# A change to a kernel

A Trainium2 kernel in raw Bass. Each change is traced through the code before it is run; then its result is given, and at the end why.

## The inputs

From the reference program:

~~~python
kernel_name = 'mk_prb_d1_jaxref_r4_4bfa24'
~~~

The reference program's inputs, by name, type and shape:

~~~text
L0_attn_x: float32 [8, 1024, 256]
L0_attn_norm_w: float32 [256]
L0_attn_Win: float32 [256, 512]
L0_attn_b_in: float32 [512]
L0_attn_conv_w: float32 [512, 1, 4]
L0_attn_conv_b: float32 [512]
L0_attn_A: float32 [512, 16, 16]
L0_attn_Bm: float32 [512, 16, 1]
L0_attn_Cm: float32 [512, 1, 16]
L0_attn_Wout: float32 [512, 256]
L0_attn_b_out: float32 [256]
L0_ffn_centroids: float32 [16, 256]
L0_ffn_expert_biases: float32 [16]
L0_ffn_Wr: float32 [16, 256, 256]
L0_ffn_br: float32 [16, 256]
L0_ffn_Ws: float32 [2, 256, 256]
L0_ffn_bs: float32 [2, 256]
~~~

## The kernel

This version passes the check below. Parts that the changes do not touch are left out, as marked.

~~~python
import numpy as np
import concourse.bass as bass
from concourse import mybir
from contextlib import ExitStack
F32 = mybir.dt.float32
U32 = mybir.dt.uint32
I32 = mybir.dt.int32
ALU = mybir.AluOpType
ACT = mybir.ActivationFunctionType
AX = mybir.AxisListType
P = 128
BATCH, SEQ, D = 8, 1024, 256
DIN, NST, TAPS = 512, 16, 4
NE, NSH, TOPK = 16, 2, 2
NTOK = BATCH * SEQ
NT = NTOK // P
NCH = SEQ // P
KD = D // P
KI = DIN // P
CG = P // NST
NG = DIN // CG
GB = 4
NB = NG // GB
CB = CG * GB
HALO = TAPS - 1
NX = TOPK * NT + NE
REG = NTOK + P
LEVELS = 7
TROWS = 2 * P - 1
def at(i):
    return slice(i, i + 1) if isinstance(i, int) else bass.ds(i, 1)
def wait_apart(eng, sem, value, passed):
    eng.wait_ge(sem, value)
    eng.sem_inc(passed, 1)
def phase1(nc, t, U, route, partial, rows):
    ctx = ExitStack()
    with ctx:
        def sb(name, shape, dt=F32):
            return ctx.enter_context(nc.sbuf_tensor(name, shape, dt))
        def pb(name, shape, dt=F32):
            return ctx.enter_context(nc.psum_tensor(name, shape, dt))
        def sem(name):
            return ctx.enter_context(nc.semaphore(name))
        POS, TOPV, TAB = route
# ... lines 45 to 56 left out
        ident = sb("ident", [P, P])
        before = sb("before", [P, P])
# ... lines 59 to 66 left out
        zero = sb("zero1", [P, D])
# ... lines 68 to 92 left out
        mask = sb("mask", [P, 2, NE])
# ... lines 94 to 113 left out
        psX = pb("psX", [P, 2 * KD, P])
# ... lines 115 to 117 left out
        psK = pb("psRank", [P, 512])
        psT = pb("psGT", [P, 512])
        psS = pb("psS", [P, 512])
        s_passed = sem("p1_waits_passed")
        s_const = sem("p1_const_loaded")
        s_w = sem("p1_weights_loaded")
        s_prep = sem("p1_weights_prepared")
        s_x = [sem(f"p1_x_loaded{q}") for q in range(2)]
# ... lines 126 to 133 left out
        s_psX = sem("p1_transposed")
        s_XT = sem("p1_XT")
# ... lines 136 to 155 left out
        s_st = [sem(f"p1_partial_stored{r}") for r in range(R)]
# ... lines 157 to 162 left out
        NCONST = 14
        GSTEPS = 8
        block = ctx.enter_context(nc.Block())
        @block.sync
        def _(sp):
            def load(p, c):
                i = R * p + c
                if not isinstance(i, int) or i >= 2:
                    wait_apart(sp, s_r0, i - 1, s_passed)
                sp.dma_start(X[:, c % 2, :], t["x"][bass.ts(i, P), :]).then_inc(s_x[c % 2], 16)
            def store(p, c):
                i = R * p + c
                wait_apart(sp, s_acc, i + 1, s_passed)
                sp.dma_start(partial[bass.ts(i, P), :], acc[:, c % R, :]).then_inc(s_st[c % R], 16)
# ... lines 177 to 201 left out
        def _(pool):
# ... lines 203 to 253 left out
        def _(act):
            act.wait_ge(s_const, 16 * NCONST)
            def turned(p, c):
                i, q = R * p + c, c % 2
                act.wait_ge(s_psX, i + 1)
                nc.scalar.activation(XT[:, q, :, :], psX[:], ACT.Copy).then_inc(s_XT, 1)
# ... lines 260 to 263 left out
            def step(p, c, first=False, last=False):
# ... lines 265 to 290 left out
        def _(pe):
            pe.wait_ge(s_const, 16 * NCONST)
            pe.wait_ge(s_prep, 1)
            def transposes(p, c):
# ... lines 295 to 298 left out
                for j in range(2 * KD):
                    src = XN[:, r, :] if j < KD else HN[:, q, :]
# ... lines 301 to 318 left out
            def turn(p, c):
                i, q = R * p + c, c % 2
                pe.wait_ge(s_conv, 16 * (i + 1))
                if not isinstance(i, int) or i >= 1:
                    pe.wait_ge(s_U, i)
                for j in range(KI):
                    last = nc.tensor.transpose(psV[:, j, :], vT[:, q, j, :], ident[:])
                last.then_inc(s_psV, 1)
# ... lines 327 to 344 left out
            def step(p, c, first=False, last=False):
                project(p, c)
                if not first:
                    routed(p, c - 1)
                    shared(p, c - 1)
                if not last:
                    transposes(p, c + 1)
                turn(p, c)
# ... lines 353 to 364 left out
        def _(dve):
# ... lines 366 to 433 left out
            def conv(p, c, taps, last=False):
# ... lines 435 to 439 left out
                for k in taps:
                    for j in range(KI):
                        src, w = uT[:, q, j, k:k + P], convw[:, j, k:k + 1]
# ... lines 443 to 451 left out
            def places(p, c):
# ... lines 453 to 459 left out
                for k in range(TOPK):
                    last = nc.vector.scalar_tensor_tensor(spare_out[:, k, :], iota[:], idxf[:, q, k:k + 1], place[:, q, :],
# ... lines 462 to 472 left out
            def step(p, c, first=False, last=False):
# ... lines 474 to 498 left out
            nc.vector.tensor_scalar(tail[:], nxt[:, z, :], down[:], None, ALU.add).then_inc(s_tab, 1)
# ... lines 500 to 527 left out
            done(nc.vector.tensor_scalar(own_[:, 1, :], own_[:, 0, :], float(NE - 1), float(D), ALU.min, ALU.mult))
            done(nc.vector.tensor_copy(TAB[:, 0, :], own_[:, 2, :]))
            done(nc.vector.tensor_copy(TAB[:, 1, :], own_[:, 1, :]))
            done(nc.vector.tensor_tensor(shift[:, 0, :], ends[:, a, :], used[:, 2, :], ALU.subtract))
            nc.vector.tensor_scalar(shift[:, 0, :], shift[:, 0, :], float(P), None, ALU.mult)
            done(nc.vector.tensor_scalar(shift[:, 1, :], iota[:], float(REG), None, ALU.mult))
            done(nc.vector.tensor_tensor(shift[:, 0, :], shift[:, 0, :], shift[:, 1, :], ALU.subtract))
            for k in range(TOPK):
                done(nc.vector.tensor_tensor(hit[:], IDX[:, :, k:k + 1].to_broadcast([P, NT, NE]),
                                             iota[:].unsqueeze(1).to_broadcast([P, NT, NE]), ALU.is_equal))
                done(nc.vector.tensor_tensor(hit[:], hit[:], shift[:, 0, :].unsqueeze(1).to_broadcast([P, NT, NE]), ALU.mult))
# ... lines 539 to 545 stand in the diff
            return ctx.enter_context(nc.sbuf_tensor(name, shape, dt))
        def pb(name, shape, dt=F32):
# ... lines 548 to 636 stand in the diff
                    pe.wait_ge(s_Y, i - 1)
                for k in range(KD):
# ... lines 639 to 657 stand in the diff
            return ctx.enter_context(nc.sbuf_tensor(name, shape, dt))
        def pb(name, shape, dt=F32):
# ... lines 660 to 838 stand in the diff
            def step(k, q, c):
                pe.wait_ge(s_H, NCH * k + c + 1)
# ... lines 841 to 967 stand in the diff
        def sb(name, shape, dt=F32):
            return ctx.enter_context(nc.sbuf_tensor(name, shape, dt))
        def pb(name, shape, dt=F32):
            return ctx.enter_context(nc.psum_tensor(name, shape, dt))
        def sem(name):
            return ctx.enter_context(nc.semaphore(name))
        POS, TOPV, TAB = route
        NBUF = 4
        pos = sb("pos3", [P, NBUF, TOPK], U32)
        gv = sb("gv", [P, 2, TOPK])
        G = sb("G3", [P, NBUF, TOPK, D])
        WO = sb("WO", [P, KI, D])
        ident = sb("ident3", [P, P])
# ... lines 981 to 984 left out
        psY = [pb(f"psY{n}", [P, KI, P]) for n in range(2)]
        psO = [pb(f"psO{n}", [P, 512]) for n in range(2)]
        s_passed = sem("p3_waits_passed")
        s_c = sem("p3_const")
        s_Y = sem("p3_y_staged")
        s_psY = sem("p3_y_transposed")
# ... lines 991 to 999 left out
        block = ctx.enter_context(nc.Block())
        @block.sync
        def _(sp):
            sp.dma_start(WO[:], t["wout"]).then_inc(s_c, 16)
            sp.dma_start(ident[:], t["ident"]).then_inc(s_c, 16)
            sp.wait_ge(s_c, 32)
            for q in range(NBUF):
                sp.dma_start(R[:, q, :], partial[bass.ts(q, P), :]).then_inc(s_R[q], 16)
            with sp.Fori(1, NT // NBUF) as p:
                for q in range(NBUF):
                    i = NBUF * p + q
                    wait_apart(sp, s_O, i - NBUF + 1, s_passed)
                    sp.dma_start(R[:, q, :], partial[bass.ts(i, P), :]).then_inc(s_R[q], 16)
        @block.gpsimd
        def _(pool):
            def gather(i, r):
# ... lines 1016 to 1029 left out
        def _(pe):
            pe.wait_ge(s_c, 32)
            def turn(i, q):
                pe.wait_ge(s_Y, i + 1)
                if not isinstance(i, int) or i >= 2:
                    pe.wait_ge(s_YT, i - 1)
                for j in range(KI):
                    last = nc.tensor.transpose(psY[q][:, j, :], Y[:, q, j * P:(j + 1) * P], ident[:])
                last.then_inc(s_psY, 1)
# ... lines 1039 to 1055 left out
        def _(act):
            def copy(i, q):
                act.wait_ge(s_psY, i + 1)
                if not isinstance(i, int) or i >= 2:
                    act.wait_ge(s_psO, i - 1)
                nc.scalar.activation(YT[:, q, :, ::-1], psY[q][:], ACT.Copy).then_inc(s_YT, 1)
            def stage(i, q):
                if not isinstance(i, int) or i >= 2:
                    act.wait_ge(s_psY, i - 1)
                nc.scalar.activation(Y[:, q, :], U[:, at(i), :].rearrange("p a d -> p (a d)"), ACT.Copy).then_inc(s_Y, 1)
            def store(i, q):
                act.wait_ge(s_O, i + 1)
                act.dma_start(out[bass.ts(i, P), :], O[:, q, :]).then_inc(s_out[q], 16)
# ... lines 1069 to 1088 left out
        def _(dve):
            def add(i, q, n):
# ... lines 1091 to 1094 left out
                nc.vector.tensor_copy(gv[:, q % 2, :], TOPV[:, at(i), :].rearrange("p a k -> p (a k)")).then_inc(s_gv, 1)
                nc.vector.tensor_tensor(O[:, q, :], psO[q % 2][:, 0:D], R[:, q, :], ALU.add).then_inc(s_add, 1)
                dve.wait_ge(s_G[q], 32 * n + 32)
                dve.wait_ge(s_gv, i + 1)
                for k in range(TOPK):
                    dve.wait_ge(s_add, 2 * i + k + 1)
                    nc.vector.scalar_tensor_tensor(O[:, q, :], G[:, q, k, :], gv[:, q % 2, k:k + 1], O[:, q, :],
                                                   ALU.mult, ALU.add).then_inc(s_add if k == 0 else s_O, 1)
            for q in range(NBUF):
                add(q, q, 0)
            with dve.Fori(1, NT // NBUF) as p:
                for q in range(NBUF):
                    add(NBUF * p + q, q, p)
def program(nc, t, out):
# ... lines 1109 to 1122 stand in the diff
           L0_ffn_Wr, L0_ffn_br, L0_ffn_Ws, L0_ffn_bs):
    import concourse.bacc as bacc
    from concourse.bass_utils import run_bass_kernel_spmd
    def a(v):
        return np.asarray(v)
    def blocks(v, k):
        v = a(v)
        return v.reshape((k, P) + v.shape[1:]).swapaxes(0, 1)
    A = a(L0_attn_A)
    arrays = {
# ... lines 1133 to 1166 left out
~~~

## The check

Each version is built for the chip and then run in the instruction-level simulator with its race detector on. The run must end, and the outputs must be finite and agree with the reference within bounds. A version can fail by a data race, a semaphore race, a deadlock, NaN or inf, wrong values, a read of memory that it has not written, or a refusal by the build. The simulator fills memory that was never written with NaN and refuses most reads of bytes that still belong to an earlier tile.

## Change 1, to the kernel above

~~~diff
--- before.py
+++ after.py
@@ -539,7 +539,7 @@
                 done(nc.vector.tensor_reduce(moved[:, 0, :, k], hit[:], AX.X, ALU.add))
             done(nc.vector.tensor_tensor(moved[:, 1, :, :], moved[:, 0, :, :], PF[:], ALU.add))
             done(nc.vector.tensor_copy(POS[:], moved[:, 1, :, :]))
-def experts(nc, t, route, rows, results):
+def powers_and_experts(nc, t, route, rows, results, table, stash):
     ctx = ExitStack()
     with ctx:
         def sb(name, shape, dt=F32):
@@ -548,89 +548,212 @@
             return ctx.enter_context(nc.psum_tensor(name, shape, dt))
         def sem(name):
             return ctx.enter_context(nc.semaphore(name))
+        def sems(name, n):
+            return [sem(f"{name}{k}") for k in range(n)]
         POS, TOPV, TAB = route
+        NH = NB // 2
+        TPB = NX // NH
+        RX, RY = 6, 3
         W = sb("W", [P, KD, NE * D])
         ident = sb("identE", [P, P])
-        XE = sb("XE", [P, 4, D])
+        XE = sb("XE", [P, RX, D])
         XTE = sb("XTE", [P, 2, KD, P])
-        YE = sb("YE", [P, 4, D])
+        YE = sb("YE", [P, RY, D])
         psX = [pb(f"psXE{q}", [P, KD, P]) for q in range(2)]
         psY = [pb(f"psYE{q}", [P, D]) for q in range(2)]
         s_passed = sem("pe_waits_passed")
         s_c = sem("pe_const")
-        s_x = [sem(f"pe_rows_loaded{r}") for r in range(4)]
+        s_w = sem("pe_weights")
+        s_x = sems("pe_rows_loaded", RX)
         s_psX = sem("pe_transposed")
         s_XT = sem("pe_XT")
         s_psY = sem("pe_product")
         s_Y = sem("pe_copied")
-        s_st = [sem(f"pe_stored{r}") for r in range(4)]
+        s_st = sems("pe_stored", RY)
+        A1 = sb("A1", [P, NG, NST])
+        A1T = sb("A1T", [P, NG, NST])
+        Bv = sb("Bv", [P, NG])
+        Cv = sb("Cv", [P, NG])
+        own = sb("own", [P, CG])
+        zero = sb("zero", [NG, (P - 1) * CG])
+        Dm = [sb(f"Dm{z}", [P, GB, P]) for z in range(2)]
+        DT = [sb(f"DT{z}", [P, GB, P]) for z in range(2)]
+        XR = [sb(f"XR{z}", [P, GB, P + NST]) for z in range(2)]
+        YR = [sb(f"YR{z}", [P, GB, P + 1 + NST]) for z in range(2)]
+        Bblk = [sb(f"Bblk{z}", [P, GB, CG]) for z in range(2)]
+        KT = [sb(f"KT{z}", [P, GB, CG]) for z in range(2)]
+        QG = [sb(f"QG{z}", [P, GB, P]) for z in range(2)]
+        psA = [pb(f"psA{z}", [P, GB, P]) for z in range(2)]
+        psB = [pb(f"psB{z}", [P, GB, P]) for z in range(2)]
+        s_zero = sem("pw_zero")
+        s_tz = sem("pw_table_zeroed")
+        s_init = sems("pw_start", 2)
+        s_initd = sems("pw_start_diagonal_t", 2)
+        s_y1 = sems("pw_first_step", 2)
+        s_y1c = sems("pw_first_step_copied", 2)
+        s_lev = sems("pw_level", 2)
+        s_xc = sems("pw_level_x_copied", 2)
+        s_dt = sems("pw_level_diagonal_t", 2)
+        s_yc = sems("pw_level_y_copied", 2)
+        s_d = sems("pw_level_diagonal", 2)
+        s_psK = sems("pw_impulse", 2)
+        s_KT = sems("pw_impulse_copied", 2)
+        s_qgp = sems("pw_turned", 2)
+        s_QG = sems("pw_QG", 2)
+        s_sto = sems("pw_block_stored", 2)
+        NSTO = 4
+        NCONST = 6
         block = ctx.enter_context(nc.Block())
+        def bodies(eng, body):
+            body(0)
+            with eng.Fori(1, NH - 1) as h:
+                body(h)
+            body(NH - 1)
+        def slots(power, tile):
+            order = [("first", 0), ("first", 1)]
+            order += [("level", z, n) for n in range(LEVELS) for z in range(2)]
+            order += [("finish", 0), ("finish", 1)]
+            for u, piece in enumerate(order):
+                power(*piece)
+                tile(u)
+        assert 2 * (LEVELS + 2) == TPB and TPB % RX == 0
         @block.sync
         def _(sp):
-            sp.dma_start(ident[:], t["ident"]).then_inc(s_c, 16)
+            for dst, src in ((A1[:], t["A"]), (A1T[:], t["AT"]), (Bv[:], t["B"]), (Cv[:], t["C"]),
+                             (own[:], t["own"]), (ident[:], t["ident"])):
+                sp.dma_start(dst, src).then_inc(s_c, 16)
+            def load(h, u):
+                i = TPB * h + u
+                row = sp.value_load(TAB[0:1, 0, at(i)], min_val=0, max_val=(NE + 1) * REG - P)
+                if not isinstance(i, int) or i >= RX:
+                    wait_apart(sp, s_psX, i - RX + 1, s_passed)
+                sp.dma_start(XE[:, u % RX, :], rows[bass.ds(row, P), :]).then_inc(s_x[u % RX], 16)
+            def store(h, u):
+                i = TPB * h + u
+                wait_apart(sp, s_Y, i + 1, s_passed)
+                sp.dma_start(results[bass.ts(i, P), :], YE[:, u % RY, :]).then_inc(s_st[u % RY], 16)
+            for u in range(RX - 1):
+                load(0, u)
             for k in range(KD):
-                sp.dma_start(W[:, k, :], t["wr"][:, k, :]).then_inc(s_c, 16)
-            def load(p, c):
-                i, r = 4 * p + c, c % 4
-                row = sp.value_load(TAB[0:1, 0, at(i)], min_val=0, max_val=(NE + 1) * REG - P)
-                if not isinstance(i, int) or i >= 4:
-                    wait_apart(sp, s_psX, i - 3, s_passed)
-                sp.dma_start(XE[:, r, :], rows[bass.ds(row, P), :]).then_inc(s_x[r], 16)
-            for c in range(4):
-                load(0, c)
-            with sp.Fori(1, NX // 4) as p:
-                for c in range(4):
-                    load(p, c)
+                for e in range(4):
+                    n = NE * D // 4
+                    sp.dma_start(W[:, k, e * n:(e + 1) * n], t["wr"][:, k, e * n:(e + 1) * n]).then_inc(s_w, 16)
+            sp.wait_ge(s_zero, 1)
+            sp.dma_start(bass.AP(table, P * CG, [[TROWS * CG, NG], [1, (P - 1) * CG]]), zero[:]).then_inc(s_tz, 16)
+            def body(h):
+                for u in range(TPB):
+                    if not isinstance(h, int) or TPB * h + u + RX - 1 < NX:
+                        load(h, u + RX - 1)
+                    store(h, u)
+            bodies(sp, body)
+            for r in range(RY):
+                sp.wait_ge(s_st[r], 16 * (NX // RY))
+            sp.wait_ge(s_tz, 16)
+        def spread(eng, out, compact):
+            return eng.tensor_tensor(out[:].rearrange("p j (c s) -> p j c s", c=CG),
+                                     compact.unsqueeze(2).to_broadcast([P, GB, CG, NST]),
+                                     own[:].unsqueeze(1).unsqueeze(3).to_broadcast([P, GB, CG, NST]), ALU.mult)
+        def groups(h, z):
+            k = 2 * h + z
+            return slice(GB * k, GB * (k + 1)) if isinstance(k, int) else bass.ds(GB * k, GB)
         @block.gpsimd
         def _(pool):
-            def store(p, c):
-                i, r = 4 * p + c, c % 4
-                wait_apart(pool, s_Y, i + 1, s_passed)
-                pool.dma_start(results[bass.ts(i, P), :], YE[:, r, :]).then_inc(s_st[r], 16)
-            with pool.Fori(0, NX // 4) as p:
-                for c in range(4):
-                    store(p, c)
-            for r in range(4):
-                pool.wait_ge(s_st[r], 16 * (NX // 4))
+            nc.gpsimd.memset(zero[:], 0.0).then_inc(s_zero, 1)
+            pool.wait_ge(s_c, 16 * NCONST)
+            def body(h):
+                def power(what, z, n=0):
+                    if what == "first":
+                        if not isinstance(h, int) or h > 0:
+                            pool.wait_ge(s_lev[z], LEVELS * h)
+                        spread(nc.gpsimd, DT[z], A1T[:, groups(h, z), :]).then_inc(s_initd[z], 1)
+                    if what == "level" and n < LEVELS - 1:
+                        pool.wait_ge(s_xc[z], LEVELS * h + n + 1)
+                        spread(nc.gpsimd, DT[z], XR[z][:, :, P:P + NST]).then_inc(s_dt[z], 1)
+                    if what == "finish":
+                        k = 2 * h + z
+                        wait_apart(pool, s_d[z], LEVELS * (h + 1), s_passed)
+                        for m, src in enumerate((Dm[z][:], YR[z][:, :, 0:P])):
+                            pool.dma_start(stash[at(k), m, :, :, :].rearrange("a p j c -> p (a j) c"), src).then_inc(s_sto[z], 16)
+                        wait_apart(pool, s_KT[z], h + 1, s_passed)
+                        pool.dma_start(bass.AP(table, k * (GB * TROWS * CG), [[CG, P], [TROWS * CG, GB], [1, CG]]),
+                                       KT[z][:]).then_inc(s_sto[z], 16)
+                        wait_apart(pool, s_QG[z], h + 1, s_passed)
+                        pool.dma_start(stash[at(k), 2, :, :, :].rearrange("a p j c -> p (a j) c"), QG[z][:]).then_inc(s_sto[z], 16)
+                slots(power, lambda u: None)
+            bodies(pool, body)
+            for z in range(2):
+                pool.wait_ge(s_sto[z], 16 * NSTO * NH)
         @block.scalar
         def _(act):
-            def copy(p, c):
-                i, q = 4 * p + c, c % 2
-                act.wait_ge(s_psX, i + 1)
-                if not isinstance(i, int) or i >= 2:
-                    act.wait_ge(s_psY, i - 1)
-                nc.scalar.activation(XTE[:, q, :, :], psX[q][:], ACT.Copy).then_inc(s_XT, 1)
-            for c in range(4):
-                copy(0, c)
-            with act.Fori(1, NX // 4) as p:
-                for c in range(4):
-                    copy(p, c)
+            def body(h):
+                def power(what, z, n=0):
+                    if what == "level":
+                        m = 1 << n
+                        act.wait_ge(s_lev[z], LEVELS * h + n + 1)
+                        nc.scalar.activation(XR[z][:, :, P:P + NST], psA[z][:, :, m:m + NST], ACT.Copy)
+                        nc.scalar.activation(XR[z][:, :, P - 2 * m:P - m], psA[z][:, :, 0:m], ACT.Copy).then_inc(s_xc[z], 1)
+                    if what == "finish":
+                        act.wait_ge(s_psK[z], h + 1)
+                        if not isinstance(h, int) or h > 0:
+                            act.wait_ge(s_sto[z], 16 * NSTO * h)
+                        nc.scalar.activation(KT[z][:], psA[z][:, :, 0:CG], ACT.Copy).then_inc(s_KT[z], 1)
+                        act.wait_ge(s_qgp[z], h + 1)
+                        nc.scalar.activation(QG[z][:], psB[z][:], ACT.Copy).then_inc(s_QG[z], 1)
+                def tile(u):
+                    i, q = TPB * h + u, u % 2
+                    act.wait_ge(s_psX, i + 1)
+                    if not isinstance(i, int) or i >= 2:
+                        act.wait_ge(s_psY, i - 1)
+                    nc.scalar.activation(XTE[:, q, :, :], psX[q][:], ACT.Copy).then_inc(s_XT, 1)
+                slots(power, tile)
+            bodies(act, body)
         @block.vector
         def _(dve):
-            def copy(p, c):
-                i, q, r = 4 * p + c, c % 2, c % 4
-                dve.wait_ge(s_psY, i + 1)
-                if not isinstance(p, int):
-                    dve.wait_ge(s_st[r], 16 * p)
-                nc.vector.tensor_copy(YE[:, r, :], psY[q][:]).then_inc(s_Y, 1)
-            for c in range(4):
-                copy(0, c)
-            with dve.Fori(1, NX // 4) as p:
-                for c in range(4):
-                    copy(p, c)
+            dve.wait_ge(s_c, 16 * NCONST)
+            def body(h):
+                def power(what, z, n=0):
+                    if what == "first":
+                        g = groups(h, z)
+                        if not isinstance(h, int) or h > 0:
+                            dve.wait_ge(s_sto[z], 16 * NSTO * h)
+                        nc.vector.tensor_copy(XR[z][:, :, P - 1], Bv[:, g])
+                        nc.vector.tensor_copy(XR[z][:, :, P:P + NST], A1T[:, g, :])
+                        nc.vector.tensor_copy(YR[z][:, :, P], Cv[:, g])
+                        nc.vector.tensor_copy(YR[z][:, :, P + 1:P + 1 + NST], A1[:, g, :])
+                        nc.vector.tensor_tensor(Bblk[z][:], own[:].unsqueeze(1).to_broadcast([P, GB, CG]),
+                                                Bv[:, g].unsqueeze(2).to_broadcast([P, GB, CG]), ALU.mult)
+                        spread(nc.vector, Dm[z], A1[:, g, :]).then_inc(s_init[z], 1)
+                    if what == "level":
+                        m = 1 << n
+                        if n == 0:
+                            dve.wait_ge(s_y1[z], h + 1)
+                            nc.vector.tensor_copy(YR[z][:, :, P - 1], psB[z][:, :, 0]).then_inc(s_y1c[z], 1)
+                        dve.wait_ge(s_lev[z], LEVELS * h + n + 1)
+                        nc.vector.tensor_copy(YR[z][:, :, P + 1:P + 1 + NST], psB[z][:, :, m + 1:m + 1 + NST])
+                        nc.vector.tensor_copy(YR[z][:, :, P - 2 * m:P - m], psB[z][:, :, 0:m]).then_inc(s_yc[z], 1)
+                        spread(nc.vector, Dm[z], psB[z][:, :, m + 1:m + 1 + NST]).then_inc(s_d[z], 1)
+                def tile(u):
+                    i, q, r = TPB * h + u, u % 2, u % RY
+                    dve.wait_ge(s_psY, i + 1)
+                    if not isinstance(h, int) or i >= RY:
+                        dve.wait_ge(s_st[r], 16 * (TPB // RY * h + u // RY))
+                    nc.vector.tensor_copy(YE[:, r, :], psY[q][:]).then_inc(s_Y, 1)
+                slots(power, tile)
+            bodies(dve, body)
         @block.tensor
         def _(pe):
-            pe.wait_ge(s_c, 16 * (1 + KD))
-            def turn(p, c):
-                i, q, r = 4 * p + c, c % 2, c % 4
-                pe.wait_ge(s_x[r], 16 * (p + c // 4 + 1))
+            pe.wait_ge(s_c, 16 * NCONST)
+            pe.wait_ge(s_w, 16 * 4 * KD)
+            def turn(h, u):
+                i, q, r = TPB * h + u, u % 2, u % RX
+                pe.wait_ge(s_x[r], 16 * (TPB // RX * h + u // RX + 1))
                 if not isinstance(i, int) or i >= 2:
                     pe.wait_ge(s_XT, i - 1)
                 for k in range(KD):
                     last = nc.tensor.transpose(psX[q][:, k, :], XE[:, r, k * P:(k + 1) * P], ident[:])
                 last.then_inc(s_psX, 1)
-            def product(p, c):
-                i, q = 4 * p + c, c % 2
+            def product(h, u):
+                i, q = TPB * h + u, u % 2
                 col = pe.value_load(TAB[0:1, 1, at(i)], min_val=0, max_val=(NE - 1) * D)
                 pe.wait_ge(s_XT, i + 1)
                 if not isinstance(i, int) or i >= 2:
@@ -639,19 +762,49 @@
                     last = nc.tensor.matmul(psY[q][:], XTE[:, q, k, :], W[:, k, bass.ds(col, D)],
                                             start=(k == 0), stop=(k == KD - 1))
                 last.then_inc(s_psY, 1)
+            def body(h):
+                def power(what, z, n=0):
+                    if what == "first":
+                        pe.wait_ge(s_init[z], h + 1)
+                        pe.wait_ge(s_initd[z], h + 1)
+                        if not isinstance(h, int) or h > 0:
+                            pe.wait_ge(s_QG[z], h)
+                        for j in range(GB):
+                            last = nc.tensor.matmul(psB[z][:, j, 0:1], DT[z][:, j, :], YR[z][:, j, P:P + 1],
+                                                    start=True, stop=True)
+                        last.then_inc(s_y1[z], 1)
+                    if what == "level":
+                        m = 1 << n
+                        if n == 0:
+                            pe.wait_ge(s_y1c[z], h + 1)
+                        else:
+                            pe.wait_ge(s_d[z], LEVELS * h + n)
+                            pe.wait_ge(s_dt[z], (LEVELS - 1) * h + n)
+                        for j in range(GB):
+                            nc.tensor.matmul(psA[z][:, j, 0:m + NST], Dm[z][:, j, :], XR[z][:, j, P - m:P + NST],
+                                             start=True, stop=True)
+                        for j in range(GB):
+                            last = nc.tensor.matmul(psB[z][:, j, 0:m + 1 + NST], DT[z][:, j, :],
+                                                    YR[z][:, j, P - m:P + 1 + NST], start=True, stop=True)
+                        last.then_inc(s_lev[z], 1)
+                    if what == "finish":
+                        pe.wait_ge(s_xc[z], LEVELS * (h + 1))
+                        pe.wait_ge(s_d[z], LEVELS * (h + 1))
+                        for j in range(GB):
+                            last = nc.tensor.matmul(psA[z][:, j, 0:CG], YR[z][:, j, 1:P + 1], Bblk[z][:, j, :],
+                                                    start=True, stop=True)
+                        last.then_inc(s_psK[z], 1)
+                        for j in range(GB):
+                            last = nc.tensor.transpose(psB[z][:, j, :], XR[z][:, j, 0:P], ident[:])
+                        last.then_inc(s_qgp[z], 1)
+                def tile(u):
+                    if not isinstance(h, int) or TPB * h + u + 1 < NX:
+                        turn(h, u + 1)
+                    product(h, u)
+                slots(power, tile)
             turn(0, 0)
-            for c in range(4):
-                turn(0, c + 1)
-                product(0, c)
-            with pe.Fori(1, NX // 4 - 1) as p:
-                for c in range(4):
-                    turn(p, c + 1)
-                    product(p, c)
-            for c in range(4):
-                if c < 3:
-                    turn(NX // 4 - 1, c + 1)
-                product(NX // 4 - 1, c)
-def phase2(nc, t, U, table):
+            bodies(pe, body)
+def recurrence(nc, t, U, table, stash):
     ctx = ExitStack()
     with ctx:
         def sb(name, shape, dt=F32):
@@ -660,179 +813,149 @@
             return ctx.enter_context(nc.psum_tensor(name, shape, dt))
         def sem(name):
             return ctx.enter_context(nc.semaphore(name))
-        A1 = sb("A1", [P, NG, NST])
-        A1T = sb("A1T", [P, NG, NST])
-        Bv = sb("Bv", [P, NG])
-        Cv = sb("Cv", [P, NG])
-        own = sb("own", [P, CG])
-        ident = sb("ident2", [P, P])
-        zero = sb("zero", [NG, (P - 1) * CG])
-        Dm = sb("Dm", [P, GB, P])
-        DTm = sb("DTm", [P, GB, P])
+        def sems(name, n):
+            return [sem(f"{name}{k}") for k in range(n)]
+        own = sb("ownR", [P, CG])
+        ident = sb("identR", [P, P])
         D128 = sb("D128", [P, 2, GB, P])
-        XR = sb("XR", [P, GB, P + NST])
-        YR = sb("YR", [P, 2, GB, P + 1 + NST])
-        Bblk = sb("Bblk", [P, GB, CG])
-        KT = sb("KT", [P, GB, CG])
-        QG = sb("QG", [P, 2, GB, P])
-        TO = sb("TO", [P, GB, P, CG])
-        US = sb("US", [P, CB, NT])
+        QG = sb("QGR", [P, 2, GB, P])
+        YR = sb("YRR", [P, 2, GB, P])
+        TO = sb("TO", [P, 2, GB, P, CG])
+        US = sb("US", [P, 2, CB, NT])
         QS = sb("QS", [NT, GB, P])
         q0 = sb("q0", [P, GB, BATCH, NCH])
         H = sb("H", [P, GB, BATCH, NCH])
-        HM = sb("HM", [P, 2, CG, NT])
-        psA = pb("psA", [P, GB, P])
-        psB = pb("psB", [P, GB, P])
-        psK = pb("psK", [P, GB, P])
+        HM = sb("HM", [P, GB, CG, NT])
         psQ = pb("psQ", [NT, GB, P])
         psR = pb("psR", [P, GB, NT])
-        psT = [pb(f"psT{n}", [P, CG, NT]) for n in range(2)]
-        s_passed = sem("p2_waits_passed")
-        s_c = sem("p2_const")
-        s_zero = sem("p2_zero")
-        s_tz = sem("p2_table_zeroed")
-        s_init = sem("p2_block_start")
-        s_initd = sem("p2_block_start_diagonal")
-        s_y1 = sem("p2_first_step")
-        s_y1c = sem("p2_first_step_copied")
-        s_lev = sem("p2_level_done")
-        s_cp = sem("p2_level_copied")
-        s_dg = sem("p2_level_diagonal")
-        s_dgt = sem("p2_level_diagonal_t")
-        s_psK = sem("p2_impulse")
-        s_KT = sem("p2_impulse_copied")
-        s_kst = sem("p2_impulse_stored")
-        s_qgp = sem("p2_qg_transposed")
-        s_QG = sem("p2_QG")
-        s_TO = sem("p2_toeplitz")
-        s_US = sem("p2_US")
-        s_psQ = sem("p2_state_input")
-        s_QS = sem("p2_state_input_copied")
-        s_qT = sem("p2_state_input_turned")
-        s_q0 = sem("p2_q0")
-        s_rec = sem("p2_recurrence")
-        s_H = sem("p2_state")
-        s_HM = sem("p2_state_spread")
-        s_T = sem("p2_chunk_out")
-        s_Uo = sem("p2_out_written")
-        to_elem = CG
+        psS = pb("psSt", [P, GB, BATCH])
+        psT = [pb(f"psT{n}", [P, CG, NT]) for n in range(GB)]
+        s_passed = sem("re_waits_passed")
+        s_c = sem("re_const")
+        s_LQ = sems("re_state_matrices", 2)
+        s_LY = sems("re_output_matrices", 2)
+        s_TO = sems("re_toeplitz", 2)
+        s_US = sem("re_US")
+        s_psQ = sem("re_state_input")
+        s_QS = sem("re_state_input_copied")
+        s_qT = sem("re_state_input_turned")
+        s_q0 = sem("re_q0")
+        s_rec = sem("re_state_products")
+        s_H = sem("re_state")
+        s_HM = sem("re_state_spread")
+        s_Tp = sem("re_toeplitz_products")
+        s_T = sem("re_outputs")
+        s_Uo = sem("re_outputs_copied")
+        NSTEP = NCH - 1
         block = ctx.enter_context(nc.Block())
-        NCONST = 6
+        def bodies(eng, body):
+            body(0, 0, 2, 1)
+            with eng.Fori(0, (NB - 4) // 2) as g:
+                body(2 * g + 1, 1, 2, g + 1)
+                body(2 * g + 2, 0, 2, g + 2)
+            body(NB - 3, 1, 2, NB // 2 - 1)
+            body(NB - 2, 0, 1, NB // 2)
+            body(NB - 1, 1, 0, NB // 2)
         @block.sync
         def _(sp):
-            for dst, src in ((A1[:], t["A"]), (A1T[:], t["AT"]), (Bv[:], t["B"]), (Cv[:], t["C"]),
-                             (own[:], t["own"]), (ident[:], t["ident"])):
-                sp.dma_start(dst, src).then_inc(s_c, 16)
-            sp.wait_ge(s_zero, 1)
-            sp.dma_start(bass.AP(table, P * CG, [[TROWS * CG, NG], [1, (P - 1) * CG]]), zero[:]).then_inc(s_tz, 16)
-            sp.wait_ge(s_tz, 16)
-            def put(k):
-                wait_apart(sp, s_KT, k + 1, s_passed)
-                sp.dma_start(bass.AP(table, k * (GB * TROWS * CG), [[CG, P], [TROWS * CG, GB], [1, CG]]),
-                             KT[:]).then_inc(s_kst, 16)
-            def get(k):
-                wait_apart(sp, s_kst, 16 * (k + 1), s_passed)
-                wait_apart(sp, s_T, GB * k, s_passed)
+            sp.dma_start(own[:], t["own"]).then_inc(s_c, 16)
+            sp.dma_start(ident[:], t["ident"]).then_inc(s_c, 16)
+            def state_matrices(k, q):
+                for m, dst in ((0, D128), (2, QG)):
+                    sp.dma_start(dst[:, q, :, :], stash[at(k), m, :, :, :].rearrange("a p j c -> p (a j) c")).then_inc(s_LQ[q], 16)
+            def output_matrices(k, q):
+                sp.dma_start(YR[:, q, :, :], stash[at(k), 1, :, :, :].rearrange("a p j c -> p (a j) c")).then_inc(s_LY[q], 16)
                 for j in range(GB):
-                    sp.dma_start(TO[:, j, :, :], bass.AP(table, k * (GB * TROWS * CG) + j * TROWS * CG,
-                                                         [[CG, P], [1, P * CG]])).then_inc(s_TO, 16)
-            put(0)
-            get(0)
-            with sp.Fori(1, NB) as k:
-                put(k)
-                get(k)
-            sp.wait_ge(s_TO, 16 * GB * NB)
-        def spread(eng, out, compact, j):
-            return eng.tensor_tensor(out[:, j, :].rearrange("p (c s) -> p c s", c=CG),
-                                     compact.unsqueeze(1).to_broadcast([P, CG, NST]),
-                                     own[:].unsqueeze(2).to_broadcast([P, CG, NST]), ALU.mult)
-        @block.gpsimd
-        def _(pool):
-            nc.gpsimd.memset(zero[:], 0.0).then_inc(s_zero, 1)
-            pool.wait_ge(s_c, 16 * NCONST)
-            def prep(k):
-                pool.wait_ge(s_lev, LEVELS * k)
+                    sp.dma_start(TO[:, q, j, :, :], bass.AP(table, k * (GB * TROWS * CG) + j * TROWS * CG,
+                                                            [[CG, P], [1, P * CG]])).then_inc(s_TO[q], 16)
+            state_matrices(0, 0)
+            state_matrices(1, 1)
+            output_matrices(0, 0)
+            def body(k, q, more, n):
+                if more >= 1:
+                    if not isinstance(k, int) or k > 0:
+                        wait_apart(sp, s_T, GB * k, s_passed)
+                    output_matrices(k + 1, 1 - q)
+                if more >= 2:
+                    wait_apart(sp, s_rec, NSTEP * (k + 1), s_passed)
+                    state_matrices(k + 2, q)
+            bodies(sp, body)
+        @block.scalar
+        def _(act):
+            def gather(k, q, j):
+                d0 = CB * k + CG * j
+                src = U[:, :, d0:d0 + CG] if isinstance(k, int) else U[:, :, bass.ds(d0, CG)]
+                nc.scalar.activation(US[:, q, j * CG:(j + 1) * CG, :], src.rearrange("p n d -> p d n"),
+                                     ACT.Copy).then_inc(s_US, 1)
+            def input_copied(k, q):
+                act.wait_ge(s_psQ, k + 1)
+                nc.scalar.activation(QS[:], psQ[:], ACT.Copy).then_inc(s_QS, 1)
+            def q0_copied(k, q):
+                act.wait_ge(s_qT, k + 1)
+                nc.scalar.activation(q0[:].rearrange("p j b c -> p j (b c)"), psR[:], ACT.Copy).then_inc(s_q0, 1)
+            for k in range(2):
                 for j in range(GB):
-                    last = spread(nc.gpsimd, DTm, A1T[:, k * GB + j, :], j)
-                last.then_inc(s_initd, 1)
-            def level(k, n):
-                if n == LEVELS - 1:
-                    return
-                pool.wait_ge(s_cp, LEVELS * k + n + 1)
+                    gather(k, k, j)
+            input_copied(0, 0)
+            q0_copied(0, 0)
+            def body(k, q, more, n):
+                if more >= 1:
+                    input_copied(k + 1, 1 - q)
+                    q0_copied(k + 1, 1 - q)
                 for j in range(GB):
-                    last = spread(nc.gpsimd, DTm, XR[:, j, P:P + NST], j)
-                last.then_inc(s_dgt, 1)
-            def gather(k):
-                pool.wait_ge(s_psQ, k)
-                pool.wait_ge(s_T, GB * k)
-                src = U[:, :, bass.ds(k * CB, CB)] if not isinstance(k, int) else U[:, :, k * CB:(k + 1) * CB]
-                nc.gpsimd.tensor_copy(US[:], src.rearrange("p n d -> p d n")).then_inc(s_US, 1)
-            def mask(k, j):
-                if not isinstance(k, int) or GB * k + j >= 2:
-                    pool.wait_ge(s_T, GB * k + j - 1)
-                nc.gpsimd.tensor_tensor(HM[:, j % 2, :, :],
+                    act.wait_ge(s_T, GB * k + j + 1)
+                    d0 = CB * k + CG * j
+                    dst = U[:, :, d0:d0 + CG] if isinstance(k, int) else U[:, :, bass.ds(d0, CG)]
+                    nc.scalar.activation(dst.rearrange("p n e -> p e n"), psT[j][:], ACT.Copy).then_inc(s_Uo, 1)
+                    if more >= 2:
+                        gather(k + 2, q, j)
+            bodies(act, body)
+        @block.vector
+        def _(dve):
+            dve.wait_ge(s_c, 32)
+            def zero(k):
+                if not isinstance(k, int) or k > 0:
+                    dve.wait_ge(s_HM, GB * k)
+                nc.vector.memset(H[:, :, :, 0], 0.0).then_inc(s_H, 1)
+            def step(k, c):
+                dve.wait_ge(s_rec, NSTEP * k + c + 1)
+                nc.vector.tensor_tensor(H[:, :, :, c + 1], psS[:], q0[:, :, :, c], ALU.add).then_inc(s_H, 1)
+            def spread(k, j):
+                dve.wait_ge(s_H, NCH * (k + 1))
+                if not isinstance(k, int) or k > 0:
+                    dve.wait_ge(s_T, GB * (k - 1) + j + 1)
+                nc.vector.tensor_tensor(HM[:, j, :, :],
                                         H[:, j, :, :].rearrange("p b c -> p (b c)").unsqueeze(1).to_broadcast([P, CG, NT]),
                                         own[:].unsqueeze(2).to_broadcast([P, CG, NT]), ALU.mult).then_inc(s_HM, 1)
-            prep(0)
-            for n in range(LEVELS):
-                level(0, n)
-            gather(0)
-            def body(k, more):
-                if more:
-                    prep(k + 1)
-                    for n in range(LEVELS):
-                        level(k + 1, n)
-                pool.wait_ge(s_H, NCH * (k + 1))
+            def states(k):
+                zero(k)
+                for c in range(NSTEP):
+                    step(k, c)
                 for j in range(GB):
-                    mask(k, j)
-                if more:
-                    gather(k + 1)
-            body(0, True)
-            with pool.Fori(1, NB - 1) as k:
-                body(k, True)
-            body(NB - 1, False)
+                    spread(k, j)
+            states(0)
+            def body(k, q, more, n):
+                if more >= 1:
+                    states(k + 1)
+            bodies(dve, body)
         @block.tensor
         def _(pe):
-            pe.wait_ge(s_c, 16 * NCONST)
-            def first(k, q):
-                pe.wait_ge(s_init, k + 1)
-                pe.wait_ge(s_initd, k + 1)
-                for j in range(GB):
-                    last = nc.tensor.matmul(psB[:, j, 0:1], DTm[:, j, :], YR[:, q, j, P:P + 1], start=True, stop=True)
-                last.then_inc(s_y1, 1)
-            def level(k, q, n):
-                m = 1 << n
-                if n == 0:
-                    pe.wait_ge(s_y1c, k + 1)
-                else:
-                    pe.wait_ge(s_dg, LEVELS * k + n)
-                    pe.wait_ge(s_dgt, (LEVELS - 1) * k + n)
-                for j in range(GB):
-                    nc.tensor.matmul(psA[:, j, 0:m + NST], Dm[:, j, :], XR[:, j, P - m:P + NST], start=True, stop=True)
-                for j in range(GB):
-                    last = nc.tensor.matmul(psB[:, j, 0:m + 1 + NST],
-                                            DTm[:, j, :], YR[:, q, j, P - m:P + 1 + NST], start=True, stop=True)
-                last.then_inc(s_lev, 1)
-            def finish(k, q):
-                pe.wait_ge(s_cp, LEVELS * (k + 1))
-                pe.wait_ge(s_QG, k)
-                for j in range(GB):
-                    last = nc.tensor.matmul(psK[:, j, 0:CG], YR[:, q, j, 1:P + 1], Bblk[:, j, :], start=True, stop=True)
-                last.then_inc(s_psK, 1)
-                pe.wait_ge(s_KT, k + 1)
-                for j in range(GB):
-                    last = nc.tensor.transpose(psK[:, j, :], XR[:, j, 0:P], ident[:])
-                last.then_inc(s_qgp, 1)
-            def state_input(k, q):
-                pe.wait_ge(s_US, k + 1)
-                pe.wait_ge(s_QG, k + 1)
-                pe.wait_ge(s_QS, k)
+            pe.wait_ge(s_c, 32)
+            def state_input(k, q, n):
+                pe.wait_ge(s_LQ[q], 32 * n)
+                if not isinstance(k, int) or k > 0:
+                    pe.wait_ge(s_QS, k)
                 for c in range(CB):
                     j, e = c // CG, c % CG
-                    last = nc.tensor.matmul(psQ[:, j, e * NST:(e + 1) * NST], US[:, c, :],
+                    if e == 0:
+                        pe.wait_ge(s_US, GB * k + j + 1)
+                    last = nc.tensor.matmul(psQ[:, j, e * NST:(e + 1) * NST], US[:, q, c, :],
                                             QG[:, q, j, e * NST:(e + 1) * NST], start=True, stop=True)
                 last.then_inc(s_psQ, 1)
+            def turned(k):
                 wait_apart(pe, s_QS, k + 1, s_passed)
+                if not isinstance(k, int) or k > 0:
+                    wait_apart(pe, s_q0, k, s_passed)
                 for j in range(GB):
                     last = nc.tensor.transpose(psR[:, j, :], QS[:, j, :], ident[0:NT, 0:NT])
                 last.then_inc(s_qT, 1)
@@ -841,127 +964,44 @@
                 if c == 0:
                     pe.wait_ge(s_q0, k + 1)
                 for j in range(GB):
-                    last = nc.tensor.matmul(psR[:, j, 0:BATCH], D128[:, q, j, :], H[:, j, :, c], start=True, stop=True)
+                    last = nc.tensor.matmul(psS[:, j, :], D128[:, q, j, :], H[:, j, :, c], start=True, stop=True)
                 last.then_inc(s_rec, 1)
-            def outputs(k, q, j):
-                n = GB * k + j
-                if not isinstance(k, int) or n >= 2:
-                    pe.wait_ge(s_Uo, n - 1)
+            def toeplitz(k, q, j, n):
+                if not isinstance(k, int) or k > 0:
+                    pe.wait_ge(s_Uo, GB * (k - 1) + j + 1)
                 if j == 0:
-                    pe.wait_ge(s_TO, 16 * GB * (k + 1))
+                    pe.wait_ge(s_TO[q], 16 * GB * n)
                 for e in range(CG):
-                    nc.tensor.matmul(psT[j % 2][:, e, :], TO[:, j, :, e], US[:, j * CG + e, :],
+                    nc.tensor.matmul(psT[j][:, e, :], TO[:, q, j, :, e], US[:, q, j * CG + e, :],
                                      start=(e == 0), stop=False, skip_group_check=True)
-                pe.wait_ge(s_HM, n + 1)
-                nc.tensor.matmul(psT[j % 2][:].rearrange("p e n -> p (e n)"), YR[:, q, j, 0:P],
-                                 HM[:, j % 2, :, :].rearrange("p e n -> p (e n)"),
+            def carried(k, q, j, n):
+                pe.wait_ge(s_HM, GB * k + j + 1)
+                if j == 0:
+                    pe.wait_ge(s_LY[q], 16 * n)
+                nc.tensor.matmul(psT[j][:].rearrange("p e n -> p (e n)"), YR[:, q, j, :],
+                                 HM[:, j, :, :].rearrange("p e n -> p (e n)"),
                                  start=False, stop=True, skip_group_check=True).then_inc(s_T, 1)
-            def body(k, q, more):
-                if more:
-                    first(k + 1, 1 - q)
-                state_input(k, q)
-                for c in range(LEVELS):
-                    if more:
-                        level(k + 1, 1 - q, c)
-                    step(k, q, c)
-                if more:
-                    finish(k + 1, 1 - q)
+            state_input(0, 0, 1)
+            turned(0)
+            for c in range(NSTEP):
+                step(0, 0, c)
+            def body(k, q, more, n):
+                c = 0
+                if more >= 1:
+                    state_input(k + 1, 1 - q, n + q)
                 for j in range(GB):
-                    outputs(k, q, j)
-            first(0, 0)
-            for n in range(LEVELS):
-                level(0, 0, n)
-            finish(0, 0)
-            body(0, 0, True)
-            with pe.Fori(0, NB // 2 - 1) as h:
-                body(2 * h + 1, 1, True)
-                body(2 * h + 2, 0, True)
-            body(NB - 1, 1, False)
-        @block.vector
-        def _(dve):
-            dve.wait_ge(s_c, 16 * NCONST)
-            def start(k, q):
-                g = slice(GB * k, GB * (k + 1)) if isinstance(k, int) else bass.ds(GB * k, GB)
-                dve.wait_ge(s_qgp, k)
-                if not isinstance(k, int) or k >= 2:
-                    dve.wait_ge(s_T, GB * (k - 1))
-                nc.vector.tensor_copy(XR[:, :, P - 1], Bv[:, g])
-                nc.vector.tensor_copy(XR[:, :, P:P + NST], A1T[:, g, :])
-                nc.vector.tensor_copy(YR[:, q, :, P], Cv[:, g])
-                nc.vector.tensor_copy(YR[:, q, :, P + 1:P + 1 + NST], A1[:, g, :])
-                for j in range(GB):
-                    gj = GB * k + j
-                    spread(nc.vector, Dm, A1[:, gj, :], j)
-                    last = nc.vector.tensor_tensor(Bblk[:, j, :], own[:],
-                                                   Bv[:, gj:gj + 1].to_broadcast([P, CG]) if isinstance(k, int)
-                                                   else Bv[:, bass.ds(gj, 1)].to_broadcast([P, CG]), ALU.mult)
-                last.then_inc(s_init, 1)
-            def first(k, q):
-                dve.wait_ge(s_y1, k + 1)
-                nc.vector.tensor_copy(YR[:, q, :, P - 1], psB[:, :, 0]).then_inc(s_y1c, 1)
-            def level(k, q, n):
-                m = 1 << n
-                dve.wait_ge(s_lev, LEVELS * k + n + 1)
-                nc.vector.tensor_copy(XR[:, :, P - 2 * m:P - m], psA[:, :, 0:m])
-                nc.vector.tensor_copy(XR[:, :, P:P + NST], psA[:, :, m:m + NST])
-                nc.vector.tensor_copy(YR[:, q, :, P + 1:P + 1 + NST], psB[:, :, m + 1:m + 1 + NST])
-                nc.vector.tensor_copy(YR[:, q, :, P - 2 * m:P - m], psB[:, :, 0:m]).then_inc(s_cp, 1)
-                dve.wait_ge(s_cp, LEVELS * k + n + 1)
-                for j in range(GB):
-                    last = spread(nc.vector, Dm if n < LEVELS - 1 else D128[:, q, :, :],
-                                  YR[:, q, j, P + 1:P + 1 + NST], j)
-                last.then_inc(s_dg, 1)
-            def seed(k, q):
-                dve.wait_ge(s_q0, k + 1)
-                nc.vector.tensor_copy(H[:, :, :, 1], q0[:, :, :, 0]).then_inc(s_H, 1)
-            def step(k, q, c):
-                dve.wait_ge(s_rec, LEVELS * k + c + 1)
-                nc.vector.tensor_tensor(H[:, :, :, c + 1], psR[:, :, 0:BATCH], q0[:, :, :, c], ALU.add).then_inc(s_H, 1)
-            start(0, 0)
-            first(0, 0)
-            for n in range(LEVELS):
-                level(0, 0, n)
-            def body(k, q, more):
-                if more:
-                    start(k + 1, 1 - q)
-                    first(k + 1, 1 - q)
-                dve.wait_ge(s_HM, GB * k)
-                nc.vector.memset(H[:, :, :, 0], 0.0).then_inc(s_H, 1)
-                for c in range(LEVELS):
-                    if more:
-                        level(k + 1, 1 - q, c)
-                    step(k, q, c)
-            body(0, 0, True)
-            with dve.Fori(0, NB // 2 - 1) as h:
-                body(2 * h + 1, 1, True)
-                body(2 * h + 2, 0, True)
-            body(NB - 1, 1, False)
-        @block.scalar
-        def _(act):
-            def finish(k, q):
-                act.wait_ge(s_psK, k + 1)
-                act.wait_ge(s_kst, 16 * k)
-                nc.scalar.activation(KT[:], psK[:, :, 0:CG], ACT.Copy).then_inc(s_KT, 1)
-                act.wait_ge(s_qgp, k + 1)
-                nc.scalar.activation(QG[:, q, :, :], psK[:], ACT.Copy).then_inc(s_QG, 1)
-            def body(k, q, more):
-                act.wait_ge(s_psQ, k + 1)
-                nc.scalar.activation(QS[:], psQ[:], ACT.Copy).then_inc(s_QS, 1)
-                act.wait_ge(s_qT, k + 1)
-                nc.scalar.activation(q0[:].rearrange("p j b c -> p j (b c)"), psR[:], ACT.Copy).then_inc(s_q0, 1)
-                if more:
-                    finish(k + 1, 1 - q)
-                for j in range(GB):
-                    act.wait_ge(s_T, GB * k + j + 1)
-                    d0 = CB * k + CG * j
-                    dst = U[:, :, d0:d0 + CG] if isinstance(k, int) else U[:, :, bass.ds(d0, CG)]
-                    nc.scalar.activation(dst.rearrange("p n e -> p e n"), psT[j % 2][:], ACT.Copy).then_inc(s_Uo, 1)
-            finish(0, 0)
-            body(0, 0, True)
-            with act.Fori(0, NB // 2 - 1) as h:
-                body(2 * h + 1, 1, True)
-                body(2 * h + 2, 0, True)
-            body(NB - 1, 1, False)
+                    toeplitz(k, q, j, n)
+                    if more >= 1:
+                        if j == 0:
+                            turned(k + 1)
+                        else:
+                            step(k + 1, 1 - q, c)
+                            c += 1
+                    carried(k, q, j, n)
+                    if more >= 1:
+                        step(k + 1, 1 - q, c)
+                        c += 1
+            bodies(pe, body)
 def phase3(nc, t, U, route, partial, results, out):
     ctx = ExitStack()
     with ctx:
@@ -1109,14 +1149,15 @@
     partial = nc.dram_tensor("partial", [NTOK, D], F32, kind="Internal")
     rows = nc.dram_tensor("rows", [(NE + 1) * REG, D], F32, kind="Internal")
     results = nc.dram_tensor("results", [NX * P, D], F32, kind="Internal")
+    stash = nc.dram_tensor("stash", [NB, 3, P, GB, P], F32, kind="Internal")
     table = nc.dram_tensor("responses", [NG, TROWS, CG], F32, kind="Internal")
     with nc.sbuf_tensor("U", [P, NT, DIN], F32) as U:
         with (nc.sbuf_tensor("POS", [P, NT, TOPK], U32) as POS, nc.sbuf_tensor("TOPV", [P, NT, TOPK], F32) as TOPV,
               nc.sbuf_tensor("TAB", [1, 2, NX], I32) as TAB):
             route = POS, TOPV, TAB
             phase1(nc, t, U, route, partial, rows)
-            experts(nc, t, route, rows, results)
-            phase2(nc, t, U, table)
+            powers_and_experts(nc, t, route, rows, results, table, stash)
+            recurrence(nc, t, U, table, stash)
             phase3(nc, t, U, route, partial, results, out)
 def kernel(L0_attn_x, L0_attn_norm_w, L0_attn_Win, L0_attn_b_in, L0_attn_conv_w, L0_attn_conv_b, L0_attn_A,
            L0_attn_Bm, L0_attn_Cm, L0_attn_Wout, L0_attn_b_out, L0_ffn_centroids, L0_ffn_expert_biases,
~~~

### Trace

1. The diff by hunk.
 - `experts` becomes `powers_and_experts`: XE ring 4 to 6, YE ring 4 to 3, new `s_w`; block powers move here with `A1, Dm, DT, XR, YR, Bblk, KT, QG` and banks `psA, psB`, in two halves z.
 - sync and gpsimd: row loads and stores both on sp; pool builds `DT` and issues four stash/table DMAs per block on `s_sto[z]`.
 - scalar, vector, tensor: power pieces interleaved with 18 expert tiles per body.
 - `phase2` becomes `recurrence`: `D128`, `QG`, `YR`, `TO`, `US` doubled; single `QS`, `q0`, `H`, `HM`, `psQ`, `psR`, `psS`; four `psT`.
 - `program`: new DRAM `stash`, new calls.

2. Space in `powers_and_experts`, bytes per partition. U 131072, POS 512, TOPV 512, TAB 1152: 133248. W 32768, ident 512, XE 6144, XTE 2048, YE 3072: 177792. A1 and A1T 8192, Bv and Cv 512, own 32, zero 4064: 190592. Dm and DT 8192, XR 4608, YR 4640, Bblk 256, KT 256, QG 4096: 212640. The Trainium skill's SBUF page gives 224 KiB less 16 KiB, about 208 KiB. It fits by about 200 bytes; rounding each YR tile to 32 bytes costs 32 more. `recurrence` totals 207520.

3. Banks. Powers: psXE two, psYE two, psA two, psB two, eight at one bank each. Recurrence: psQ, psR, psS and four psT, seven. psA and psB rows are 4 x 128 fp32, one bank; the widest level writes 64 + 1 + 16 = 81 of 128 columns.

4. Shapes. `spread` uses [P,4,8,16] with three free dims; the broadcast `compact` and `own` do not merge further. The skill's three 3-D patterns for tensor_tensor hold them. The Vector call takes one PSUM input, `psB`; the Pool call takes only SBUF.

5. Expert tiles. NX = 144, NH = 8, TPB = 18. Turn u = 17 asks for u + 1 = 18: slot 0, count 3h + 4, matching load 18h + 18. The load of i waits `s_psX` >= i - 5, so the turn of i - 6 has read the slot. DVE waits `s_st[r]` at 16(6h + u//3), exactly the earlier stores; the tail is 16·48. `s_w` is 8 DMAs, and the wait is 16·4·2 = 128. These close.

6. Power levels. PE level n > 0 waits `s_d` at 7h + n and `s_dt` at 6h + n. `s_dt` follows pool's `s_xc` wait, so ACT's psA reads and XR writes are done; `s_d` follows DVE's psB reads and YR writes. In level 6, pool skips; `finish` waits `s_xc` and `s_d` at 7(h + 1). Level 6 leaves A^128 in Dm, which is stashed.

7. Block reuse. Does DVE `first` overwrite tiles still being stored? It waits `s_sto[z]` at 64h, all four DMAs. The last DMA follows `s_QG`, hence PE's `s_qgp`, so XR, YR and Bblk reads are over too. PE waits `s_QG[z]` at h before touching psB. ACT's later `s_sto` wait at 64h is already met through DVE's wait, before any increment of block h. Closed.

8. Deadlock in the first phase. Every engine follows the same slot order; PE's `turn(u + 1)` precedes ACT's need in slot u + 1, and `finish` waits only for pieces in earlier slots. DVE's `first` waits on stores whose sources ACT finished in the previous body. No cycle.

9. Recurrence loads. The n arguments are k//2 + 1: 1, 1, 2, up to 7, 7, 8, 8. `state_input(k + 1, 1 - q, n + q)` gives 1 for block 1 and 2 for block 2. LQ adds 32 per load, LY 16, TO 64; waits agree. Slot reuse for TO and YR waits `s_T` at 4k; for D128 and QG, `s_rec` at 7(k + 1). Closed.

10. US, psT, HM. `gather(k + 2, q, j)` follows `s_T` at 4k + j + 1, after every read of that slice. `toeplitz` waits `s_Uo` at 4(k - 1) + j + 1. `spread` waits `s_T` for the prior HM[j]. `psS`: `step` c + 1 waits `s_H`, which DVE's read of psS raises. Closed.

11. `q0` is a single buffer. ACT writes it: `act.wait_ge(s_qT, k + 1)` then `nc.scalar.activation(q0[:]...`. DVE reads it: `nc.vector.tensor_tensor(H[:, :, :, c + 1], psS[:], q0[:, :, :, c], ALU.add)`, c from 0 to 6. Is the last read, c = 6 of block k, finished before block k + 1 is written?

 Block 0 by hand. PE's prologue ends with `step(0, 0, 6)`, which waits `s_H` >= 7: the memset and DVE steps 0 to 5. That matmul raises `s_rec` to 7, on which DVE's step 6 begins; its completion raises `s_H` to 8.

 PE then goes on into `body(0, 0, 2, 1)`. `state_input(1, 1, 1)` waits `s_LQ[1]` >= 32, `s_QS` >= 1, and `s_US` 5 to 8. `toeplitz(0, 0, 0, 1)` waits only `s_TO[0]` >= 64. `turned(1)` waits `s_QS` >= 2 and `s_q0` >= 1, then raises `s_qT` to 2. None of these values comes from DVE step 6.

 ACT's `q0_copied(1, 1)` waits `s_qT` >= 2 and writes all of q0. The earlier waits in its stream are `s_psQ` 1 and 2 and `s_qT` 1; none involves `s_H` 8.

12. Could another edge supply the order? The first PE wait that implies DVE step 6 is `carried(0, 0)` on `s_HM` >= 1, since `spread` waits `s_H` >= 8; it stands after `turned(1)`. `step(1, 1, 0)` waits `s_H` >= 9, also later. US gathers for block 1 are in ACT's prologue. The matrices of block 1 are loaded at the start; the load of block 2 waits `s_rec` 7, which shows only PE's product done. So the read of q0[..., 6] and the rewrite of q0 are unordered.

13. A middle trip, k = 5: `turned(6)` precedes `carried(5, 0)`; the `s_Uo` wait is 17, which shows `carried(4, 0)`. That precedes `step(5, .., 6)`, so it orders nothing. ACT's preceding body ends on `s_T` 20, raised by `carried(4, 3)`, again before `step(5, .., 6)`. Same gap on every block change through k = 14.

14. Other single buffers: QS is rewritten only after `s_psQ`, behind the earlier transposes on PE; psR is guarded by `s_q0`; H column 0 is written after `s_HM` and `s_rec`. They hold.

15. Forecast: the first phase orders its accesses, with the SBUF total tight. The certain missing edge is on `q0`, DVE step 6 against ACT's copy for the next block, already in body 0. In practice the state-input matmuls, a copy and the transposes lie between, so values would usually be right; a race detector that judges by ordering reports it. A data race is forecast; the remaining doubt is that the long gap hides it.

Verdict before the run: it fails with a data race (chance of passing: 21 in 100).

### Result

The version failed with a data race.

~~~text
RaceCondition: Single-core race (core 0)
WRITE(q0) without proper synchronization with prior op READ(q0) which is DVE instruction #3334, but this WRITE is only synchronized with DVE instructions through #3333.
Prior Instruction I-7616 : DVE TensorTensor wait:S[re_state_products]>=7 out=[dt.float32@H_set+7:[[256, 128], [8, 32]]] in=[dt.float32@psSt_set:[[32, 128], [1, 32]], dt.float32@q0_set+6:[[256, 128], [8, 32]]] op=AluOpType.add  update:S[re_state]++1
Current Instruction I-7385 : ACT Activation wait:S[re_state_input_turned]>=2 out=[dt.float32@q0_set:[[256, 128], [1, 256]]] in=[dt.float32@psR_set:[[256, 128], [1, 256]], 0, 1, 0] func=ActivationFunctionType.Copy  update:S[re_q0]++1
~~~

## Trying a fix

Step 11 found it: READ(q0) I-7616, DVE #3334 after `re_state_products` 7, is block 0's last step; ACT's WRITE I-7385 waits `re_input_turned` under its full name `re_state_input_turned` 2, covering DVE only to #3333. ACT needs `s_H` at `NCH * k` before rewriting.

~~~diff
--- before.py
+++ after.py
@@ -893,4 +893,6 @@
             def q0_copied(k, q):
                 act.wait_ge(s_qT, k + 1)
+                if not isinstance(k, int) or k > 0:
+                    act.wait_ge(s_H, NCH * k)
                 nc.scalar.activation(q0[:].rearrange("p j b c -> p j (b c)"), psR[:], ACT.Copy).then_inc(s_q0, 1)
             for k in range(2):
~~~

Each block raises `s_H` eight times, so `NCH * k` includes the previous block's last `q0` read. PE has already issued that step before `turned(k)`, and DVE needs nothing from the waiting copy, so no cycle appears. The next increment, in `zero(k)`, follows the counted ones through `s_HM`. No space is added. The remaining risk is a second fault later in the recurrence or in phase 3; the other printed single buffers look ordered, so passing is likely. Chance of passing: 88 in 100.

The patched version passed the check.

The pass confirms the cause: with the wait on `s_H`, the race is gone and no second fault showed; the patched version was not run on a chip. The patch cures the fault. It gives up only the overlap of the `q0` copy with the last Vector step; the same wait in PE's `turned`, before its transposes, should also serve. The name "`re_input_turned`" used above the patch is not printed: the semaphore is `re_state_input_turned` throughout.

## Why change 1 failed

The Trainium skill's overview calls unsynchronised concurrent access to the same memory a real hazard, and the check asks for an order. Before the change, the next block's `state_input`, transposes included, followed `outputs`, which waits for `s_HM`; Pool raised that after `s_H` reached `NCH * (k + 1)`. Moving `turned(k + 1)` before `carried` lost this edge. A chip lacks the order too; whether the write ever arrives early enough to harm was not run.

The trace in hindsight. The forecast was right, and by the real cause. Step 11 decided it, and steps 12 and 13 rightly ruled out other edges.

Step 8 is false where it says "`finish` waits only for pieces in earlier slots". The Scalar engine's `finish` waits for `s_psK`, raised by PE's `finish` in the same slot, and Pool's waits for `s_KT` and `s_QG` there too. These waits run one way, so there is still no cycle. The step is also wrong that ACT finished the sources of the stores that DVE's `first` waits for: of the four, ACT wrote only `KT` and `QG`, and DVE itself wrote `Dm` and `YR`.

The patched version, which adds just the one wait, shows that the tight space total of step 2 builds and that the remaining orders satisfy the check. Step 15's "values would usually be right" is a guess that no run tested.

To carry over. When a software pipeline moves the next block's production ahead of the current block's consumers, check each reused buffer for an order, by one wait or a chain of waits, that covers its last reader's completion, not merely the product that starts that reader.
